# A change to a kernel

A Trainium2 kernel in raw Bass. Each change is traced through the code before it is run; then its result is given, and at the end why.

## The inputs

From the reference program:

~~~python
kernel_name = 'mk_seq_postln_d1_jaxref_r4_fd86f1'
_drawn_inputs = setup_inputs
def setup_inputs(seed: int=0):
    np.random.seed(seed)
    _w = jnp.asarray
    def _L0_attn_setup():
        import math
        import jax, jax.numpy as jnp
        import numpy as np
        N_HEADS = 16
        D_EMBED = 256
        key = jax.random.key(seed)
        ks = jax.random.split(key, 5)
        b, l, d = (2, 512, D_EMBED)
        return {'x': jax.random.normal(ks[0], (b, l, d), dtype=jnp.float32), 'w_in': jax.random.normal(ks[1], (3 * d, d), dtype=jnp.float32) * 0.02, 'b_in': jax.random.normal(ks[2], (3 * d,), dtype=jnp.float32) * 0.02, 'w_out': jax.random.normal(ks[3], (d, d), dtype=jnp.float32) * 0.02, 'b_out': jax.random.normal(ks[4], (d,), dtype=jnp.float32) * 0.02}
    _L0_attn_in = _L0_attn_setup()
    def _L0_ffn_setup():
        import jax, jax.numpy as jnp
        import numpy as np
        N_HEAD = 16
        N_ACTIVE = 4
        D_MODEL = 256
        D_ATTN = 64
        B = 4
        S = 512
        key = jax.random.key(seed)
        ks = jax.random.split(key, 6)
        sc = 1.0 / np.sqrt(D_MODEL).astype(np.float32)
        return {'x': jax.random.normal(ks[0], (B, S, D_MODEL), jnp.float32), 'Wq': jax.random.normal(ks[1], (D_MODEL, N_HEAD * D_ATTN), jnp.float32) * sc, 'bq': jnp.zeros((N_HEAD * D_ATTN,), jnp.float32), 'Wk': jax.random.normal(ks[2], (D_MODEL, N_HEAD * D_ATTN), jnp.float32) * sc, 'bk': jnp.zeros((N_HEAD * D_ATTN,), jnp.float32), 'Wv': jax.random.normal(ks[3], (D_MODEL, N_HEAD * D_ATTN), jnp.float32) * sc, 'bv': jnp.zeros((N_HEAD * D_ATTN,), jnp.float32), 'Wr': jax.random.normal(ks[4], (D_MODEL, N_HEAD), jnp.float32) * sc, 'br': jnp.zeros((N_HEAD,), jnp.float32), 'Wo': jax.random.normal(ks[5], (N_ACTIVE * D_ATTN, D_MODEL), jnp.float32) * (1.0 / np.sqrt(N_ACTIVE * D_ATTN).astype(np.float32)), 'bo': jnp.zeros((D_MODEL,), jnp.float32)}
    _L0_ffn_in = _L0_ffn_setup()
    _d = {'L0_attn_x': _L0_attn_in['x'], 'L0_attn_w_in': _L0_attn_in['w_in'], 'L0_attn_b_in': _L0_attn_in['b_in'], 'L0_attn_w_out': _L0_attn_in['w_out'], 'L0_attn_b_out': _L0_attn_in['b_out'], 'L0_ffn_Wq': _L0_ffn_in['Wq'], 'L0_ffn_bq': _L0_ffn_in['bq'], 'L0_ffn_Wk': _L0_ffn_in['Wk'], 'L0_ffn_bk': _L0_ffn_in['bk'], 'L0_ffn_Wv': _L0_ffn_in['Wv'], 'L0_ffn_bv': _L0_ffn_in['bv'], 'L0_ffn_Wr': _L0_ffn_in['Wr'], 'L0_ffn_br': _L0_ffn_in['br'], 'L0_ffn_Wo': _L0_ffn_in['Wo'], 'L0_ffn_bo': _L0_ffn_in['bo']}
    _x0 = _d['L0_attn_x']
    _d['L0_attn_x'] = jax.random.normal(jax.random.fold_in(jax.random.key(seed), 1), (4, 2048, 256), dtype=_x0.dtype)
    del _x0
    return _d
def setup_inputs(seed=0):
    import zlib
    import numpy as np
    out = dict(_drawn_inputs(seed))
    spreads = {'L0_ffn_bq': (0.0, 0.8),
     'L0_ffn_bk': (0.0, 0.8),
     'L0_ffn_bv': (0.0, 0.1),
     'L0_ffn_br': (0.0, 0.1),
     'L0_ffn_bo': (0.0, 0.1)}
    factors = {'L0_attn_b_in': 5.613}
    for name, (base, spread) in spreads.items():
        noise = np.random.default_rng([zlib.crc32(name.encode()), seed]).standard_normal(out[name].shape)
        drawn = base * np.exp(spread * noise) if base else spread * noise
        out[name] = jnp.asarray(drawn.astype(out[name].dtype))
    for name, factor in factors.items():
        out[name] = (out[name] * factor).astype(out[name].dtype)
    return out
~~~

## The kernel

This version passes the check below. Parts that the changes do not touch are left out, as marked.

~~~python
import concourse.bass as bass
from concourse import mybir
from collections import defaultdict
from contextlib import ExitStack
F32 = mybir.dt.float32
BF16 = mybir.dt.bfloat16
U32 = mybir.dt.uint32
I32 = mybir.dt.int32
ALU = mybir.AluOpType
ACT = mybir.ActivationFunctionType
AX = mybir.AxisListType
P = 128
B, L, D = 4, 2048, 256
NT = L // P
KC = D // P
CH = 512
NCH = L // CH
TPC = CH // P
AH, AD = 16, D // 16
GH = P // AD
FH, FD = 4, 64
NR = 16
LV = 3
Q_LEVEL = (0, 0, 0, 1, 1, 2)
K_LEVEL = (0, 1, 2, 0, 1, 0)
SK = len(Q_LEVEL) * AD
TILE = 1024
HALF = L // TILE
EPS = 1e-5
PAIRS = FH // 2
GROUPS = PAIRS * NCH
STEPS = L // P
P_SLOTS = 5
DVE_ADDS = (9, 11, 13, 15)
DVE_READS = (DVE_ADDS[0] - 1,) + DVE_ADDS
A_TILES = AH * NT * HALF
HEAD_TILES = NT * HALF
ROWS = AH * NT
ROW_SLOTS = 3
LOWS = 4
CHUNK_ROW = [ROWS - NT + (c + 1) * TPC - 1 for c in range(NCH)]
CHUNK_LAST = [A_TILES - HEAD_TILES + (c + 1) * TPC * HALF - 1 for c in range(NCH)]
RING = 8
BURST = 4
BURSTS = STEPS // BURST
AHEAD = 32
EARLY = 8
ROUNDS = {0: "TSSTSTSTVVVV", 12: "AASTAASTSATASTAAAVVAAVAV", 16: "STAASTAASTAASTAAAVAVAAVAAVAA"}
LEAD = "SAAAASAAAASAAAASAAAATTTTVVVV"
HALVES = ("VP", "FV", "OP", "FO")
PARTS = {"QP": 2, "KP": 2, "FK": 2, "FQ": 2, "VP": 4, "FV": 4, "OP": 4, "FO": 4, "D": 2}
GAP = 0.6
URGENT = ("M", "J", "AT", "OT", "OP", "OPh", "X1", "RT")
PATIENT = {k: 20 for k in ("QP", "KP", "VP", "XT", "FK", "FQ", "FV", "OP", "FO", "OT", "X1", "D", "R", "RT")}
PATIENT.update({"FK": 30, "FQ": 30})
NEAR = 12
def tile_of(j):
    hd, k = divmod(j, HEAD_TILES)
    return hd, k // 4 * 2 + k % 2, k % 4 // 2
def work_lists():
    main, late, scores, products, inputs, tiles, seam = [], [], [], [], [], [], []
    def place(units, start, span):
        return [(start + span * i / len(units), u) for i, u in enumerate(units)]
    chunks = range(NCH)
    first = [("XT", 0, 0)]
    for c in chunks:
        first += [("QP", 0, 0, c)] + [("XT", 0, c + 1)] * (c + 1 < NCH) + [("KP", 0, 0, c)]
    inputs += place(first, -3, 1)
    rest = [u for c in chunks for u in (("QP", 0, 1, c), ("KP", 0, 1, c), ("VP", 0, c))]
    for b in range(1, B):
        for c in chunks:
            rest += [("XT", b, c)] + [(kind, b, h, c) for h in range(2) for kind in ("QP", "KP")] + [("VP", b, c)]
    inputs += place(rest, -0.97, 0.9)
    tiles += place([("A", 0, j) for j in range(A_TILES)], -1, 1)
    near = AHEAD / A_TILES
    rounds = GROUPS * STEPS // BURST
    behind = STEPS // BURST
    def spot_of(r, part):
        b, k = divmod(r, rounds)
        if b == B:
            return B + (k + part) / rounds
        return b + near + (1 - near) * (k + part) / rounds
    for b in range(B):
        if b + 1 < B:
            tiles += place([("A", b + 1, j) for j in range(AHEAD)], b, near)
        later = [u for c in range(NCH) for u in (("FK", b, 1, c), ("FV", b, c))] + [("FQ", b, 1, 0)]
        late += [(spot_of(b * rounds + behind * (i + 1) / len(later), 0.0), u) for i, u in enumerate(later)]
        main += [(spot_of(b * rounds + behind * g - behind / 2, 0), ("FQ", b, g % PAIRS, g // PAIRS)) for g in range(2, GROUPS)]
    given = [AHEAD] * B
    for r in range(B * rounds + behind):
        b, k = divmod(r, rounds)
        if r < behind or b == B - 1 and k < behind:
            spots = LEAD
        elif b + 1 < B:
            spots = ROUNDS[16 if A_TILES - given[b] > 12 * (rounds - k) - EARLY else 12]
        else:
            spots = ROUNDS[0]
        take = {"S": r * BURST, "T": r * BURST - STEPS, "V": r * BURST - STEPS}
        for i, kind in enumerate(spots):
            spot = spot_of(r, i / len(spots))
            if kind == "A":
                if b + 1 < B and given[b] < A_TILES:
                    tiles.append((spot, ("A", b + 1, given[b])))
                    given[b] += 1
                continue
            n = take[kind]
            take[kind] += 1
            if not 0 <= n < B * GROUPS * STEPS:
                continue
            at, step = divmod(n, STEPS)
            if kind != "S" and b == B - 1 and k < behind:
                spot = b + near * (k + i / len(spots)) / behind
            elif kind == "S" and b == B - 1:
                lead = STEPS + BURST
                m = n - b * GROUPS * STEPS
                spot = spot_of(r - 1, i / len(spots)) if m >= lead else spot_of(b * rounds, behind * m / lead)
            unit = (kind, at // GROUPS, at % GROUPS, step)
            (products if kind == "V" else scores).append((spot, unit))
            if kind == "T" and step == 0:
                main += [(spot, (m,) + unit[1:3]) for m in ("M", "BC")[:1 + (unit[1] == B - 1)]]
            if kind == "V" and at:
                was = ((at - 1) // GROUPS, (at - 1) % GROUPS)
                main += [(spot, ("D",) + was)] * (step == 3) + [(spot, ("R",) + was)] * (step == 6)
                if at // GROUPS + 1 < B:
                    main += [(spot, ("FO", was[0], was[1] // PAIRS))] * (step == 9 and was[1] % PAIRS == 1)
                else:
                    main += [(spot, ("FO",) + divmod((at - 2) // PAIRS, NCH))] * (step == 2 and at % PAIRS == 1)
    for b in range(B - 1):
        tiles += [(b + 0.9999, ("A", b + 1, j)) for j in range(given[b], A_TILES)]
    spot_a = {t[1:]: spot for spot, t in tiles}
    for b in range(B):
        done = [spot_a[b, j] for j in CHUNK_LAST]
        seam += [(done[c], (kind, b, c)) for c, kind in ((0, "OT"), (0, "OP"), (0, "X1"), (1, "OT"), (1, "OP"))]
        seam += [(done[c], (kind, b, c)) for c, kind in ((2, "OT"), (2, "OP"), (1, "X1"))]
        rest = [("OT", b, 3), ("OP", b, 3), ("X1", b, 2), ("X1", b, 3), ("RT", b)]
        rest += [("FK", b, 0, c) for c in range(NCH)] + [("FQ", b, 0, 0)]
        seam += place(rest, max(b, done[3]), near)
    main += [(B + 0.99, ("D", B - 1, GROUPS - 1)), (B + 0.99, ("R", B - 1, GROUPS - 1)), (B + 0.99, ("FO", B - 1, NCH - 1))]
    for units in (main, late, scores, products, tiles):
        units.sort(key=lambda entry: entry[0])
    for units in (main, late, inputs, seam):
        whole, units[:] = list(units), []
        for spot, t in whole:
            parts = PARTS.get(t[0], 1)
            units += [(spot + i * GAP / A_TILES, ("part", i) + t if i + 1 < parts else t) for i in range(parts)]
    return [main, scores, products, inputs, tiles, late, seam]
def plan():
    lists = work_lists()
    engine, cost, needs, banks_of, reader, extra = {}, {}, {}, {}, {}, {}
    def unit(name, us, after, late=0.0):
        engine[name], cost[name], needs[name], extra[name] = name[0], us, list(after), late
    def fill(tag, us, banks, after, read_by):
        parts = PARTS.get(tag[0], 1)
        for i in range(parts):
            name = ("PE",) + (("part", i) if i + 1 < parts else ()) + tag
            unit(name, us / parts, after if i == 0 else [])
            banks_of[name] = 0
            if tag[0] in HALVES and i % 2 == 0:
                banks_of[name] = 1
                reader[name] = read_by if i else read_by[:1] + (tag[0] + "h",) + tag[1:]
            elif i == 0:
                banks_of[name], reader[name] = banks, read_by
    pe = lambda *t: ("PE",) + t
    act = lambda *t: ("ACT",) + t
    dve = lambda *t: ("DVE",) + t
    pool = lambda *t: ("POOL",) + t
    sp = lambda *t: ("SP",) + t
    nm = lambda k, b, c: ((dve if k == "OP" and (c + 1 == NCH or b + 1 == B and c) or k == "FO" and b + 1 == B else pool)("NM", k, b, c))
    r_done = lambda b, g: (pool if b + 1 < B else dve)("R", b, g)
    y_done = lambda k, b, c: pool("YA", k, b, c) if b + 1 < B else dve(k, b, c)
    jobs = [t for at, t in lists[3] if t[0] == "XT"]
    norms = []
    for b in range(B):
        norms += [("OP", b, 0)] + [("FO", b - 1, 2)] * (b > 0) + [("OP", b, c) for c in range(1, NCH)]
        norms += [("FO", b - 1, 3)] * (b > 0) + [("FO", b, 0), ("FO", b, 1)]
    norms += [("FO", B - 1, 2), ("FO", B - 1, 3)]
    for i, job in enumerate(jobs):
        b, c = job[1:]
        unit(sp("LX", b, c), 0.6, [pe(*jobs[i - 2])] if i >= 2 else [], 3.0 if i >= 2 else 9.0)
        fill(job, 1.07, 2, [sp("LX", b, c)], act(*job))
        free = []
        if b:
            free = [pe(k, b - 1, h, c) for k in ("QP", "KP") for h in range(2)] + [pe("VP", b - 1, c)]
        unit(act(*job), 1.02, [pe(*job)] + free)
        fill(("VP", b, c), 3.72, 2, [act(*job)], act("VP", b, c))
        unit(act("VPh", b, c), 0.6, [pe("part", 1, "VP", b, c)] + ([sp("SV", "VP", *jobs[i - 2][1:])] if i >= 2 else []))
        unit(act("VP", b, c), 0.6, [pe("VP", b, c), act("VPh", b, c)])
        unit(pool("VP", b, c), 2.45, [act("VP", b, c)])
        unit(sp("SV", "VP", b, c), 0.6, [pool("VP", b, c)], 2.5)
        unit(sp("LV", b, c), 0.6, [sp("SV", "VP", b, c)] + ([pe("OT", b - 1, c)] if b else []), 3.0)
    halves = [t[1:] for at, t in lists[3] if t[0] == "QP"]
    for i, half in enumerate(halves):
        for kind, eng in (("QP", act), ("KP", act)):
            t, two = (kind,) + half, (kind,) + halves[i - 2]
            fill(t, 1.85, 1, [act("XT", half[0], half[2])], eng(*t))
            split = dve if kind == "QP" and half[:2] == (0, 0) else pool
            was = dve if kind == "QP" and two[1:3] == (0, 0) else pool
            unit(eng(*t), 0.6, [pe(*t)] + ([was("LV", *two)] if i >= 2 else []))
            unit(split("LV", *t), 3.4 if split is pool else 2.5, [eng(*t)] + ([sp("SV", *two)] if i >= 2 else []))
            unit(sp("SV", *t), 0.6, [split("LV", *t)], 2.5)
    for b in range(B):
        for hd in range(AH):
            k = b * AH + hd - 2
            free = [pe("A", k // AH, (k % AH + 1) * HEAD_TILES - 1)] if k >= 0 else []
            for load, what in (("LQ", "QP"), ("LK", "KP")):
                after = [sp("SV", what, b, hd // GH, c) for c in range(NCH)]
                unit(sp(load, b, hd), 2.9, after + free + ([sp("LK", b, hd - 1)] if hd and load == "LQ" else []), 2.5)
        for j in range(A_TILES):
            fill(("A", b, j), 0.47, 2, [sp("LQ", b, j // HEAD_TILES), sp("LK", b, j // HEAD_TILES)] if j % HEAD_TILES == 0 else [], dve("A", b, j))
            hd, t, half = tile_of(j)
            k = b * ROWS + hd * NT + t
            free = [dve("A", b, j - 2)] if half else [act("A", *divmod(k - ROW_SLOTS, ROWS))] if k >= ROW_SLOTS else []
            unit(dve("A", b, j), 1.17, [pe("A", b, j)] + free)
            if half:
                unit(act("A", b, hd * NT + t), 1.98, [dve("A", b, j)])
        for c in range(NCH):
            join = dve if b + 1 == B and c + 1 == NCH else pool
            unit(dve("J", b, c), 0.6, [act("A", b, CHUNK_ROW[c])] + ([pool("AT", b - 1, c)] if b else []))
            unit(join("AT", b, c), 1.3 if join is dve else 2.2, [dve("J", b, c), sp("LV", b, c)])
            fill(("OT", b, c), 1.07, 2, [join("AT", b, c)], act("OT", b, c))
            unit(act("OT", b, c), 1.02, [pe("OT", b, c)] + ([pe("OP", b, c - 1)] if c else [pe("FO", b - 2, NCH - 1)] if b >= 2 else []))
            fill(("X1", b, c), 1.07, 2, [nm("OP", b, c)], act("X1", b, c))
            free = []
            if b:
                free = [pe(k, b - 1, p, c) for k in ("FK", "FQ") for p in range(PAIRS)] + [pe("FV", b - 1, c), dve("RT", b - 1, 0)]
                free += [pe("FO", b - 1, c)] if c + 1 < NCH else []
            unit(act("X1", b, c), 1.5, [pe("X1", b, c)] + free)
        unit(dve("RT", b, 0), 0.2, [act("X1", b, NCH - 1)])
        fill(("RT", b), 0.3, 1, [dve("RT", b, 0)], dve("RT", b, 1))
        unit(dve("RT", b, 1), 0.6, [pe("RT", b)])
        unit(act("RT", b), 0.5, [dve("RT", b, 1)])
        unit(dve("RT", b, 2), 2.5, [act("RT", b)])
        for part in range(3):
            unit(sp("LW", b, part), 4.3, [dve("RT", b, 2)], 2.5)
        for c in range(NCH):
            for p in range(PAIRS):
                free = [pe("T", b - 1, GROUPS - PAIRS + p, c * TPC + TPC - 1)] if b else []
                fill(("FK", b, p, c), 1.9, 1, [sp("LW", b, p)] + free, act("FK", b, p, c))
                unit(act("FK", b, p, c), 0.69, [pe("FK", b, p, c)])
                fill(("FQ", b, p, c), 1.9, 1, [sp("LW", b, p)], act("FQ", b, p, c))
                unit(act("FQ", b, p, c), 0.6, [pe("FQ", b, p, c)])
            free = [pe("V", b - 1, GROUPS - 1, c * TPC + TPC - 1)] if b else []
            fill(("FV", b, c), 3.72, 2, [sp("LW", b, 2)] + free, act("FV", b, c))
            unit(act("FVh", b, c), 0.6, [pe("part", 1, "FV", b, c)])
            unit(act("FV", b, c), 0.6, [pe("FV", b, c), act("FVh", b, c)])
            unit(pool("FV", b, c), 2.45, [act("FV", b, c)])
        for g in range(GROUPS):
            p, c = g % PAIRS, g // PAIRS
            one, two = [(k // GROUPS, k % GROUPS) if k >= 0 else None for k in (b * GROUPS + g - 1, b * GROUPS + g - 2)]
            for n in range(STEPS):
                t, at = (b, g, n), (b * GROUPS + g) * STEPS + n
                fill(("S",) + t, 0.86, 2, [act("FK", b, p, n % NCH), act("FQ", b, p, c)], dve("S", *t))
                unit(dve("S", *t), 1.165, [pe("S", *t)] + ([dve("M", *two)] if two and n == 0 else []))
                if b + 1 < B:
                    fill(("T",) + t, 1.17, 2, [act("M", b, g)] if n == 0 else [], act("T", *t))
                else:
                    fill(("T",) + t, 0.86, 2, [], dve("C", *t))
                after = [pe("T", *t)]
                if at >= P_SLOTS:
                    og, on = divmod(at - P_SLOTS, STEPS)
                    old = (og // GROUPS, og % GROUPS)
                    adder = dve("E", *old, max(on, DVE_ADDS[0])) if og + 1 == B * GROUPS and on in DVE_READS else None
                    after += [pe("V", *old, on), adder or pool("T", *old, max(on, 1))]
                if b + 1 == B:
                    unit(dve("C", *t), 1.2, after + [act("BC", b, g)])
                    after = [dve("C", *t)]
                unit(act("T", *t), 1.0, after)
                last = b * GROUPS + g + 1 == B * GROUPS
                if last and n in DVE_ADDS:
                    unit(dve("E", *t), 1.2, [act("T", *t), act("T", b, g, n - 1)] + ([pe("D", *one)] if n == DVE_ADDS[0] else []))
                elif n and not (last and n + 1 == DVE_ADDS[0]):
                    after = [act("T", *t), act("T", b, g, n - 1)]
                    unit(pool("T", *t), 2.34, after + ([pe("D", *two)] if two and n == 1 else []))
                unit(pe("V", *t), 0.89, [act("T", b, g, n - n % BURST + BURST - 1 if b + 1 < B else n | 1), pool("FV", b, n // TPC)])
                burst = BURST if b + 1 < B else STEPS
                banks_of[pe("V", *t)] = 1 if n % burst == 0 else 0
                if n % burst == 0:
                    reader[pe("V", *t)] = act("V", b, g, n // burst)
            unit(dve("M", b, g), 0.3, [dve("S", b, g, n) for n in range(STEPS)] + ([pool("M", *two)] if two else []))
            unit(pool("M", b, g), 1.0, [dve("M", b, g)] + ([pe("M", *one)] if one else []))
            fill(("M", b, g), 0.4, 1, [pool("M", b, g)], act("M", b, g))
            unit(act("M", b, g), 0.6, [pe("M", b, g)] + ([pe("T", *two, STEPS - 1)] if two else []))
            if b + 1 == B:
                fill(("BC", b, g), 0.6, 2, [act("M", b, g)], act("BC", b, g))
                unit(act("BC", b, g), 1.0, [pe("BC", b, g)] + ([dve("C", *two, STEPS - 1)] if two and two[0] == b else []))
                unit(act("V", b, g, 0), 0.5, [pe("V", b, g, STEPS - 1)] + ([r_done(*two)] if two else []))
            for q in range(BURSTS if b + 1 < B else 0):
                free = []
                if q == 0:
                    free = [r_done(*two)] if two else []
                else:
                    k = (b * GROUPS + g) * (BURSTS - 1) + q - 1 - 2
                    if k >= 0:
                        free = [pool("V", k // (BURSTS - 1) // GROUPS, k // (BURSTS - 1) % GROUPS, k % (BURSTS - 1) + 1)]
                unit(act("V", b, g, q), 0.5, [pe("V", b, g, q * BURST + BURST - 1)] + free)
                if q:
                    unit(pool("V", b, g, q), 1.2, [act("V", b, g, q), act("V", b, g, 0)])
            last = [n for n in range(1, STEPS) if pool("T", b, g, n) in engine][-1:]
            sums = [pool("T", b, g, last[0])] + ([dve("E", b, g, DVE_ADDS[-1])] if b * GROUPS + g + 1 == B * GROUPS else [])
            fill(("D", b, g), 1.85 * len(sums), 1, sums, dve("D", b, g))
            unit(dve("D", b, g), 0.2, [pe("D", b, g)] + ([pool("D", *one)] if one else []))
            unit(pool("D", b, g), 0.6, [dve("D", b, g)] + ([pe("R", *one)] if one else []))
            fill(("R", b, g), 0.75, 1, [pool("D", b, g)], (act if b + 1 < B else dve)("R", b, g))
            free = [pe("OP", b + 1, NCH - 1)] if b + 1 < B and c + 1 == NCH else []
# ... lines 305 to 347 left out
    def arrive(n, now):
        nonlocal queued
        if n[0] == "PE":
            pe_ready.add(n)
        else:
            ready[n[0]].append((n[1] not in URGENT and n[2] != "OP", now, rank[n], n))
            queued += n[0] == "DVE"
    def pick(count):
        pairs = [(i, i + 1) for i in range(0, RING - 1, 2)]
        if count == 2:
            whole = [q for q in pairs if free.issuperset(q)]
            whole += [(i, i + 1) for i in range(1, RING - 1, 2) if free.issuperset((i, i + 1))]
            return whole[0] if whole else None
        odd = [i for i in range(RING - 1, -1, -1) if i in free and not any(i in q and free.issuperset(q) for q in pairs)]
        return (odd or sorted(free))[:1]
    def start(n, now, us):
        running[n[0]] = n
        order[n[0]].append(n)
        events.append((now + us, 0, rank[n], n))
# ... lines 367 to 370 left out
    while True:
        if "PE" not in running:
            best = None
            for i, units in enumerate(lists):
                if at[i] < len(units):
                    spot, t = units[at[i]]
                    n = ("PE",) + t
                    if n in pe_ready and (not banks_of[n] or pick(banks_of[n])):
                        key = spot
                        if best is None or key < best[0]:
                            best = (key, i, n)
            kind = best and best[2][3 if best[2][1] == "part" else 1]
            if not queued and kind in PATIENT and at[4] < len(tiles):
                spot, t = tiles[at[4]]
                if pe(*t) in pe_ready and pick(2) and spot < best[0] + PATIENT[kind] / A_TILES:
                    best = (spot, 4, pe(*t))
            if best:
# ... lines 388 to 427 left out
def build(nc, x, w_in, b_in, w_out, b_out, wq, bq, wk, bk, wv, bv, wr, br, wo, bo, out):
    ctx = ExitStack()
    with ctx:
        sb = lambda name, shape, dt=F32: ctx.enter_context(nc.sbuf_tensor(name, shape, dt))
        sem = lambda name: ctx.enter_context(nc.semaphore(name))
        ctx.enter_context(nc.allow_non_contiguous_dma(reason="bias columns"))
        x1_dram = nc.dram_tensor("x1_rows", [B * NT, P, D], F32).ap()
        qk_dram = nc.dram_tensor("qk_levels", [B, 2, 2, LV, P, L], BF16).ap()
        v_dram = nc.dram_tensor("v_rows", [B, NCH, P, TPC * D], F32).ap()
# ... lines 437 to 471 left out
        def foT(c):
            return oT[:, :, :] if c + 1 == NCH else x1T[:, :, c * CH:(c + 1) * CH]
# ... lines 474 to 494 left out
        xT = flat(fq[:, :, :]).rearrange("p (s c n) -> p s c n", s=NCH, c=KC)
        levels = flat(fk[:, :, :])[:, 0:6 * CH].bitcast(BF16).rearrange("p (i s v n) -> p i s v n", i=2, s=2, v=LV)
        rest_pool = flat(fk[:, :, :])[:, 6 * CH:7 * CH]
        rest_dve = flat(fk[:, :, :])[:, 7 * CH:8 * CH]
# ... lines 499 to 507 left out
        ps = ctx.enter_context(nc.psum_tensor("ps", [P, 8, CH], F32))
        bank = lambda n: ps[:, n, :]
        def two_banks(at):
            return ps[:, at[0]:at[1] + 1:at[1] - at[0], :]
# ... lines 512 to 524 left out
        total_ready, att_ready = sem("total_ready"), sem("att_ready")
        o_ready, oT_ready = sem("o_ready"), sem("oT_ready")
        res_in = [sem("res_in_even"), sem("res_in_odd")]
        res_ready, y_half, y_ready, bn_ready = sem("res_ready"), sem("y_half"), sem("y_ready"), sem("bn_ready")
# ... lines 529 to 545 left out
        N_CONST = 5
        HEAD_DMAS = 12
        LEVEL_STEPS = 4
        BN_STEPS = 3
        NEWTON_STEPS = 5
        ROUTE_STEPS = 11
        QK_DMAS, V_DMAS = 4 * FH // PAIRS, 2 * FH
        order, held, freed, again, planned = plan()
        def filling(n):
            if n[1] == "part":
                return (n[3] + "h",) + n[4:] if n[3] in HALVES and n[2] == 1 else None
            return n[1:] if n in held and n[1] != "V" else None
# ... lines 558 to 574 left out
        for what in ("QP", "KP"):
            assert halves == [n[3:] for n in order["SP"] if n[1:3] == ("SV", what)]
            assert halves == [n[3:] for e in ("DVE", "POOL") for n in order[e] if n[1:3] == ("LV", what)]
        assert jobs == [n[1:] for n in order["ACT"] if n[1] == "XT"]
        assert [t[1:] for t in jobs] == [n[2:] for e in ("ACT", "POOL") for n in order[e] if n[1] == "VP"][:len(jobs)]
# ... lines 580 to 583 left out
        tile_no = lambda b, j: nth["DVE", "A", b, j]
# ... lines 585 to 602 left out
        read_by = {("ACT", "XT"): xT_ready, ("ACT", "KP"): k32_ready, ("DVE", "A"): min_ready, ("ACT", "OT"): oT_ready,
                   ("ACT", "X1"): x1T_ready, ("ACT", "FK"): fk_ready, ("ACT", "T"): probs_ready, ("ACT", "M"): frows_ready, ("ACT", "V"): part_ready,
                   ("ACT", "BC"): bc_ready, ("DVE", "C"): less_max,
                   ("ACT", "VPh"): v_half, ("ACT", "VP"): v_copied, ("ACT", "QP"): q32_ready, ("ACT", "FQ"): fq_ready, ("ACT", "FVh"): vals_half, ("ACT", "FV"): vals_copied,
                   ("DVE", "S"): smax_ready, ("DVE", "D"): frec_ready, ("DVE", "R"): foT_ready, ("ACT", "R"): r_copied}
        block = ctx.enter_context(nc.Block())
        @block.sync
        def _(sp):
# ... lines 611 to 615 left out
            def load_x(b, c):
                i = job_no[b, c]
                if i >= 2:
                    sp.wait_ge(filled, fill_no[jobs[i - 2]])
                sp.dma_start(x_rows[:, i % 2, :, :], x_chunks[b, c]).then_inc(x_in[i % 2], 16)
# ... lines 621 to 629 left out
            for n in order["SP"]:
# ... lines 631 to 634 left out
                elif kind == "SV" and at[0] == "VP":
# ... lines 636 to 638 left out
                    sp.dma_start(v_dram[b, c], v_new[:, i % 2, :, :].rearrange("p t d -> p (t d)")).then_inc(v_out[i % 2], 16)
                elif kind == "LV":
                    b, c = at
                    i = job_no[b, c]
# ... lines 643 to 665 left out
                elif kind == "LR":
                    what, b, c = at
                    i = norm_no[at]
                    if i >= 2:
                        old = norms[i - 2]
                        if old[1] + 1 < B:
                            sp.wait_ge(y_added, nth["POOL", "YA", *old])
                        else:
                            sp.wait_ge(y_ready, i - 1)
                    if what == "FO":
                        j = norm_no["OP", b, c]
                        sp.wait_ge(y_out[j % 2], (j // 2 + 1) * 16)
                    sp.dma_start(res[:, i % 2, :, :], (x_chunks if what == "OP" else x1_chunks)[b, c]
                                 ).then_inc(res_in[i % 2], 16)
                elif kind == "SY":
                    what, b, c = at
                    i = norm_no[at]
                    sp.wait_ge(n_ready[i % 2], i // 2 + 1)
                    sp.dma_start((x1_chunks if what == "OP" else out_chunks)[b, c], y[:, i % 2, :, :]
                                 ).then_inc(y_out[i % 2], 16)
                else:
                    b, part = at
                    cols = lambda w, i: w[:, bass.ds(i * FD, FD)].rearrange("(c p) n -> p c n", p=P)
                    if part == 0:
                        sp.wait_ge(rt, (b + 1) * ROUTE_STEPS)
                        if b:
                            sp.wait_ge(fk_ready, b * PAIRS * NCH)
                            sp.wait_ge(fq_ready, b * PAIRS * NCH)
                            sp.wait_ge(fv_ready, b * NCH)
                        heads = [sp.value_load(head_i[0:1, h:h + 1], min_val=0, max_val=NR - 1) for h in range(FH)]
                    if part < PAIRS:
                        for s, (w, bias) in ((1, (wk, bk)), (0, (wq, bq))):
                            for h in range(2 * part, 2 * part + 2):
                                half = (h % 2) * FD
                                sp.dma_start(wqk_sel[:, :, s, h * FD:(h + 1) * FD], cols(w, heads[h])
                                             ).then_inc(wqk_in[part], 16)
                                sp.dma_start(bqk_sel[half:half + FD, s, part:part + 1],
                                             bias[bass.ds(heads[h] * FD, FD)].rearrange("(p a) -> p a", a=1)
                                             ).then_inc(wqk_in[part], 16)
                    else:
                        for h, i in enumerate(heads):
                            sp.dma_start(wv_sel[:, :, h * FD:(h + 1) * FD], cols(wv, i)).then_inc(wv_in, 16)
                            sp.dma_start(bv_sel[:, h * FD:(h + 1) * FD],
                                         bv[bass.ds(i * FD, FD)].partition_broadcast(P)).then_inc(wv_in, 16)
            for i in range(2):
                sp.wait_ge(y_out[i], len(norms) // 2 * 16)
        def split_levels(eng, what, i, w32, rest, steps, done):
            level = lambda lv: levels[:, i % 2, what, lv, :]
            eng.wait_ge(done, i + 1)
            if i >= 2:
                eng.wait_ge(levels_out[what][i % 2], i // 2 * 16)
            if i:
                eng.wait_ge(steps, i * LEVEL_STEPS)
            eng.tensor_copy(level(0), w32).then_inc(steps, 1)
            eng.wait_ge(steps, i * LEVEL_STEPS + 1)
            eng.tensor_tensor(rest, w32, level(0), ALU.subtract).then_inc(steps, 1)
            eng.wait_ge(steps, i * LEVEL_STEPS + 2)
            eng.tensor_copy(level(1), rest).then_inc(steps, 1)
            eng.wait_ge(steps, i * LEVEL_STEPS + 3)
            eng.tensor_tensor(level(2), rest, level(1), ALU.subtract).then_inc(steps, 1)
        def scale_rows(eng, i, steps):
            s, done = i % 2, nth_norm[i] * NEWTON_STEPS
            r, v, n = rstd[:, s, :], var[:, s, :], newt[:, s, :]
            eng.wait_ge(bn_ready, (i + 1) * BN_STEPS)
            eng.tensor_scalar(v, mv[:, s, :, 1], EPS, None, ALU.add).then_inc(steps, 1)
            eng.wait_ge(rstd_ready, i + 1)
            eng.tensor_tensor(n, r, r, ALU.mult).then_inc(steps, 1)
            eng.wait_ge(steps, done + 2)
            eng.tensor_tensor(n, n, v, ALU.mult).then_inc(steps, 1)
            eng.wait_ge(steps, done + 3)
            eng.tensor_scalar(n, n, -0.5, 1.5, ALU.mult, ALU.add).then_inc(steps, 1)
            eng.wait_ge(steps, done + 4)
            eng.tensor_tensor(r, r, n, ALU.mult).then_inc(steps, 1)
            eng.wait_ge(steps, done + 5)
            for t in range(TPC):
                last = eng.tensor_scalar(y[:, s, t, :], y[:, s, t, :], mv[:, s, t, 0:1], rstd[:, s, t:t + 1],
                                         ALU.subtract, ALU.mult)
            last.then_inc(n_ready[s], 1)
        def chunk_sums(b, c):
            return esum[:, b % 2, c * TPC:(c + 1) * TPC, :].rearrange("p t a -> p (t a)")
        def chunk_att(c):
            return att[:, c * TPC:(c + 1) * TPC, :].rearrange("p t a -> p (t a)")
        def weigh_rows(eng, b, c):
            rows = vrows[:, c * TPC:(c + 1) * TPC, :].rearrange("p t (h i) -> p t h i", h=AH)
            eng.wait_ge(total_ready, b * NCH + c + 1)
            eng.tensor_tensor(chunk_att(c), chunk_att(c), chunk_sums(b, c), ALU.mult
                              ).then_inc(att_ready, 1)
            eng.wait_ge(att_ready, b * NCH + c + 1)
            eng.wait_ge(v_in[c], (b + 1) * 16)
            eng.tensor_tensor(rows, rows, att[:, c * TPC:(c + 1) * TPC, :].unsqueeze(3).to_broadcast(
                [P, TPC, AH, AD]), ALU.mult).then_inc(o_ready, 1)
        @block.gpsimd
        def _(pool):
            pool.memset(ident[:, :], 0.0).then_inc(const_made, 1)
            pool.memset(one[:, :], 1.0).then_inc(const_made, 1)
            pool.memset(eps[:, :], EPS).then_inc(const_made, 1)
            pool.memset(ones[:, :], 1.0).then_inc(const_made, 1)
            pool.memset(minus16[:, :], -1.0).then_inc(const_made, 1)
            pool.memset(flevels[:, :, :, :], 0.0).then_inc(const_made, 1)
            pool.wait_ge(const_made, 6)
            pool.affine_select(out=ident[:, :], in_=ident[:, :], compare_op=ALU.not_equal, fill=1.0, base=0,
                               pattern=[[-1, P]], channel_multiplier=1).then_inc(const_made, 1)
            pool.wait_ge(const_made, 7)
            pool.tensor_copy(ident16[:, :], ident[:, :]).then_inc(const_made, 1)
            for n in order["POOL"]:
                kind, at = n[1], n[2:]
                if kind == "LV":
                    what, b, h, c = at
                    i = half_no[b, h, c]
                    if what == "QP":
                        split_levels(pool, 0, i, q32[:, i % 2, :], rest_pool, q_split, q32_ready)
                    else:
                        split_levels(pool, 1, i, k32[:, i % 2, :], rest_pool, k_split, k32_ready)
                elif kind == "AT":
                    weigh_rows(pool, *at)
                elif kind == "RB":
                    i = norm_no[at]
                    bias = b_out_rows if at[0] == "OP" else bo_rows
                    pool.wait_ge(const_in, 16 * N_CONST)
                    pool.wait_ge(res_in[i % 2], (i // 2 + 1) * 16)
                    pool.tensor_tensor(res[:, i % 2, :, :], res[:, i % 2, :, :],
                                       bias[:, :].unsqueeze(1).to_broadcast([P, TPC, D]), ALU.add).then_inc(res_ready, 1)
                elif kind == "NM":
                    scale_rows(pool, norm_no[at], newt_pool)
                elif kind == "YA":
                    i = norm_no[at]
                    pool.wait_ge(res_ready, i + 1)
                    pool.wait_ge(y_half, i + 1)
                    pool.wait_ge(y_ready, i + 1)
                    pool.tensor_tensor(y[:, i % 2, :, :], y[:, i % 2, :, :], res[:, i % 2, :, :], ALU.add).then_inc(y_added, 1)
                elif kind == "VP":
                    i = job_no[at]
                    pool.wait_ge(v_half, i + 1)
                    pool.wait_ge(v_copied, i + 1)
                    pool.wait_ge(wT_read, 5)
                    pool.tensor_tensor(v_new[:, i % 2, :, :], v_new[:, i % 2, :, :],
                                       bv_rows[:, :].unsqueeze(1).to_broadcast([P, TPC, D]), ALU.add).then_inc(v_new_ready, 1)
                elif kind == "FV":
                    b, c = at
                    rows = vals[:, c * TPC:(c + 1) * TPC, :]
                    pool.wait_ge(vals_half, b * NCH + c + 1)
                    pool.wait_ge(vals_copied, b * NCH + c + 1)
                    pool.wait_ge(wv_in, (b + 1) * V_DMAS * 16)
                    pool.tensor_tensor(rows, rows, bv_sel[:, :].unsqueeze(1).to_broadcast([P, TPC, FH * FD]),
                                       ALU.add).then_inc(fv_ready, 1)
                elif kind == "M":
                    b, g = at
                    k = group_no(b, g)
                    level = lambda i: flevels[:, :, :, i]
                    top = fmax[:, g % 2, :, :]
                    pool.wait_ge(fmax_ready, k + 1)
                    if k:
                        pool.wait_ge(filled, fill_no["M", (k - 1) // GROUPS, (k - 1) % GROUPS])
                    pool.tensor_copy(level(0), top).then_inc(flevels_step, 1)
                    pool.wait_ge(flevels_step, k * 3 + 1)
                    pool.tensor_tensor(frest[:, :, :], top, level(0), ALU.subtract).then_inc(flevels_step, 1)
                    pool.wait_ge(flevels_step, k * 3 + 2)
                    pool.tensor_copy(level(1), frest[:, :, :]).then_inc(flevels_step, 1)
                    pool.wait_ge(flevels_step, k * 3 + 3)
                    pool.tensor_tensor(level(2), frest[:, :, :], level(1), ALU.subtract).then_inc(flevels_ready, 1)
                elif kind == "T":
                    b, g, s = at
                    k, slot, before = group_no(b, g), slot_of(b, g, s), slot_of(b, g, max(s, 1) - 1)
                    total = facc[:, g % 2, :]
                    pool.wait_ge(probs_ready, step_no(b, g, s))
                    if s == 1:
                        if k >= 2:
                            pool.wait_ge(filled, fill_no["D", (k - 2) // GROUPS, (k - 2) % GROUPS])
                        pool.tensor_tensor(total, probs[:, before, :], probs[:, slot, :], ALU.add).then_inc(facc_ready, 1)
                    else:
                        pool.wait_ge(facc_ready, nth[n] - 1)
# ... lines 837 to 860 left out
        def _(pe):
# ... lines 862 to 882 left out
            def pieces(kind, piece, count):
                parts = PARTS.get(kind, 1)
                return range(count * piece // parts, count * (piece + 1) // parts)
            def project_rows(kind, piece, banks, rowsT, w):
                for t in pieces(kind, piece, TPC):
                    for cc in range(KC):
                        last = pe.matmul(ps[:, banks[t // 2], (t % 2) * D:(t % 2 + 1) * D],
                                         rowsT[:, cc, t * P:(t + 1) * P], w[:, cc, :],
                                         start=(cc == 0), stop=(cc == KC - 1))
                if (t + 1) % 2 == 0:
                    last.then_inc(filled, 1)
            def transpose_rows(banks, rows):
                for cc in range(KC):
                    for t in range(TPC):
                        last = pe.transpose(ps[:, banks[cc], t * P:(t + 1) * P], rows[:, t, cc * P:(cc + 1) * P],
                                            ident[:, :])
                last.then_inc(filled, 1)
            def project(kind, piece, banks, wT, columns):
                for cc in pieces(kind, piece, KC):
                    last = pe.matmul(bank(banks[0]), wT(cc), columns(cc), start=(cc == 0), stop=(cc == KC - 1))
                if cc == KC - 1:
                    last.then_inc(filled, 1)
            for n in order["PE"]:
# ... lines 906 to 947 left out
                elif kind == "OT":
                    b, c = at
                    pe.wait_ge(o_ready, b * NCH + c + 1)
                    transpose_rows(banks, vrows[:, c * TPC:(c + 1) * TPC, :])
                elif kind == "OP":
# ... lines 953 to 959 left out
                elif kind == "RT":
# ... lines 961 to 966 left out
                    last.then_inc(filled, 1)
                elif kind in ("FK", "FQ"):
                    b, p, c = at
                    s = 1 if kind == "FK" else 0
                    pe.wait_ge(wqk_in[p], (b + 1) * QK_DMAS * 16)
                    project(kind, piece, banks, lambda cc: wqk_sel[:, cc, s, p * P:(p + 1) * P], lambda cc: x1T[:, cc, c * CH:(c + 1) * CH])
# ... lines 973 to 980 left out
                else:
# ... lines 982 to 984 left out
                    if kind == "S":
                        s = at[2]
                        qs, ks = c * CH + s // NCH * P, s % NCH * CH
                        if c == 0 and s < NCH:
                            pe.wait_ge(fk_ready, nth["ACT", "FK", b, pair, s])
                        if s == 0:
                            pe.wait_ge(fq_ready, nth["ACT", "FQ", b, pair, c])
                        for h, rows in two:
                            last = pe.matmul(bank(banks[h]), fq[rows, pair, qs:qs + P], fk[rows, pair, ks:ks + CH],
# ... lines 994 to 1054 left out
        def _(act):
            act.preload_act_table_set("natural_log_exp_and_others")
            act.wait_ge(const_made, 8)
            for n in order["ACT"]:
# ... lines 1059 to 1063 left out
                if kind == "A":
# ... lines 1065 to 1067 left out
                    if b >= 2 and r == 0:
                        act.wait_ge(o_ready, (b - 1) * NCH)
                    k = b * ROWS + r
                    row = scores[:, k % ROW_SLOTS, :]
# ... lines 1072 to 1100 left out
                elif kind == "X1":
                    b, c = at
                    if b:
                        act.wait_ge(filled, max([fill_no[k, b - 1, p, c] for k in ("FK", "FQ") for p in range(PAIRS)]
                                                + [fill_no["FV", b - 1, c]]))
                        if c + 1 < NCH:
# ... lines 1107 to 1112 left out
                elif kind == "RT":
                    b, = at
                    act.wait_ge(rt, b * ROUTE_STEPS + 3)
                    act.activation(route[:, NR:2 * NR], route[:, 0:NR], ACT.Exp, bias=route[:, 48:49],
                                   accum_out=route[:, 49:50]).then_inc(rt_e, 1)
                elif kind == "FK":
                    b, p, c = at
                    act.wait_ge(wqk_in[p], (b + 1) * QK_DMAS * 16)
# ... lines 1121 to 1126 left out
                    act.activation(fk[:, p, c * CH:(c + 1) * CH], bank(banks[0]), ACT.Identity,
                                   bias=bqk_sel[:, 1, p:p + 1]).then_inc(fk_ready, 1)
                elif kind == "FQ":
                    b, p, c = at
                    act.wait_ge(wqk_in[p], (b + 1) * QK_DMAS * 16)
# ... lines 1132 to 1223 left out
        def _(dve):
# ... lines 1225 to 1246 left out
            def row_stats(i, half):
                s = i % 2
                for r in (2 * half, 2 * half + 1):
                    last = dve.bn_stats(st[:, s, r, :], y[:, s, r, :])
                last.then_inc(bn_ready, 1)
                if half:
                    dve.wait_ge(bn_ready, i * BN_STEPS + 2)
                    for r in range(TPC):
                        last = dve.bn_aggr(mv[:, s, r, :], st[:, s, r, :])
                    last.then_inc(bn_ready, 1)
# ... lines 1257 to 1276 left out
            for n in order["DVE"]:
# ... lines 1278 to 1282 left out
                if kind == "A":
# ... lines 1284 to 1294 left out
                    dve.tensor_scalar(scores[:, k % ROW_SLOTS, half * TILE:(half + 1) * TILE].rearrange("p (a n) -> p a n", a=2),
                                      two_banks(banks), 1.0, first if half else None, ALU.mult, ALU.min,
                                      accum_out=lowest if half else first).then_inc(min_ready, 1)
                elif kind == "LV":
                    i = half_no[at[1:]]
                    split_levels(dve, 0, i, q32[:, i % 2, :], rest_dve, q_split, q32_ready)
                elif kind == "J":
                    b, c = at
                    dve.wait_ge(exp_done, max(row_no(k) for k in range(b * ROWS, b * ROWS + CHUNK_ROW[c] + 1)))
                    if b:
                        dve.wait_ge(o_ready, (b - 1) * NCH + c + 1)
                    dve.reciprocal(chunk_att(c), chunk_sums(b, c)).then_inc(total_ready, 1)
                elif kind == "AT":
                    weigh_rows(dve, *at)
                elif kind in ("OPh", "FOh"):
# ... lines 1310 to 1396 left out
_INS = ["x", "w_in", "b_in", "w_out", "b_out"]
_ALL = ["L0_attn_" + n for n in _INS] + ["L0_ffn_" + n for n in
                                         ("Wq", "bq", "Wk", "bk", "Wv", "bv", "Wr", "br", "Wo", "bo")]
def kernel(**inputs):
# ... lines 1401 to 1406 left out
    for name in _ALL:
        a = _np.ascontiguousarray(inputs[name])
        arrays[f"in_{name}"] = a
        args.append(nc.dram_tensor(f"in_{name}", a.shape, _mybir.dt.from_np(a.dtype), kind="ExternalInput").ap())
    out = nc.dram_tensor("out_rows", (B, L, D), _mybir.dt.float32, kind="ExternalOutput").ap()
# ... lines 1412 to 1415 left out
~~~

## The check

Each version is built for the chip and then run in the instruction-level simulator with its race detector on. The run must end, and the outputs must be finite and agree with the reference within bounds. A version can fail by a data race, a semaphore race, a deadlock, NaN or inf, wrong values, a read of memory that it has not written, or a refusal by the build. The simulator fills memory that was never written with NaN and refuses most reads of bytes that still belong to an earlier tile.

## Change 1, to the kernel above

~~~diff
--- before.py
+++ after.py
@@ -52,7 +52,7 @@
 GAP = 0.6
 URGENT = ("M", "J", "AT", "OT", "OP", "OPh", "X1", "RT")
 PATIENT = {k: 20 for k in ("QP", "KP", "VP", "XT", "FK", "FQ", "FV", "OP", "FO", "OT", "X1", "D", "R", "RT")}
-PATIENT.update({"FK": 30, "FQ": 30})
+PATIENT.update({"FK": 30, "FQ": 30, "V": 6})
 NEAR = 12
 def tile_of(j):
     hd, k = divmod(j, HEAD_TILES)
@@ -216,7 +216,7 @@
         for c in range(NCH):
             join = dve if b + 1 == B and c + 1 == NCH else pool
             unit(dve("J", b, c), 0.6, [act("A", b, CHUNK_ROW[c])] + ([pool("AT", b - 1, c)] if b else []))
-            unit(join("AT", b, c), 1.3 if join is dve else 2.2, [dve("J", b, c), sp("LV", b, c)])
+            unit(join("AT", b, c), 1.3 if join is dve else 2.2, [dve("J", b, c), sp("LV", b, c)] + ([pool("AT", b, c - 1)] if join is dve else []))
             fill(("OT", b, c), 1.07, 2, [join("AT", b, c)], act("OT", b, c))
             unit(act("OT", b, c), 1.02, [pe("OT", b, c)] + ([pe("OP", b, c - 1)] if c else [pe("FO", b - 2, NCH - 1)] if b >= 2 else []))
             fill(("X1", b, c), 1.07, 2, [nm("OP", b, c)], act("X1", b, c))
@@ -748,6 +748,8 @@
         def weigh_rows(eng, b, c):
             rows = vrows[:, c * TPC:(c + 1) * TPC, :].rearrange("p t (h i) -> p t h i", h=AH)
             eng.wait_ge(total_ready, b * NCH + c + 1)
+            if b + 1 == B and c + 1 == NCH:
+                eng.wait_ge(o_ready, b * NCH + c)
             eng.tensor_tensor(chunk_att(c), chunk_att(c), chunk_sums(b, c), ALU.mult
                               ).then_inc(att_ready, 1)
             eng.wait_ge(att_ready, b * NCH + c + 1)
~~~

### Trace

1. Hunks in order.
- `PATIENT` gains `"V": 6`. It is read only in the planner's PE choice and can move A tiles ahead of V units in `order["PE"]`. Ring banks and `fill_no` numbering follow.
- The planner's `unit(join("AT", b, c), ...)` gains `pool("AT", b, c - 1)` when `join is dve`. That holds only for b=3, c=3.
- `weigh_rows` gains `eng.wait_ge(o_ready, b * NCH + c)` for b=3, c=3. It adds no increment, buffer or shape.

2. Does the new wait have the right value? `o_ready` rises by one per `weigh_rows` call through `ALU.mult).then_inc(o_ready, 1)`. First call (0,0) leaves 1; (1,2), as the seventh chunk, leaves 7; (3,2) leaves 15. For (3,3) the wait is 3*4+3 = 15, so it asks for exactly the fifteen earlier calls, all on Pool, since `join` is DVE only for (3,3). The call's own increment gives 16. It does not wait on itself.

3. Could DVE block forever there? DVE needs Pool's AT(3,2). That needs `total_ready >= 15`, supplied by DVE's J(3,2), and `v_in[2] >= 64`, supplied by SP's LV(3,2). The question is whether J(3,2) might stand behind AT(3,3) in DVE's queue, or whether Pool's queue puts something before AT(3,2) that needs DVE work after AT(3,3). The new planner edge names `pool("AT", 3, 2)`, a unit that exists with engine POOL. DVE AT(3,3) starts in the plan only after that unit ends. That unit itself depends on `dve("J", b, c)` for c=2, and everything ahead of it in Pool's queue has already started. The wait and the planned order agree, so no cycle arises from this edge: AT(3,2) never depends on AT(3,3).

4. Two engines increment `att_ready` and `o_ready`; can a wait be met by the wrong increment? Pool at (3,2) waits `att_ready >= 15`. Without the wait, DVE's (3,3) increment might have stood in for Pool's. Now DVE's multiply follows `o_ready` 15, and Pool's increment to 15 follows its own `att_ready` wait. So DVE's increment from 15 to 16 comes after Pool has passed. PE's OT(3,2) waits `o_ready` 15; DVE's increment cannot help reach 15, because it starts only at 15. OT(3,3) waits 16 and needs DVE's. These counts stay ordered. `total_ready` is raised by DVE J alone, in queue order.

5. Now the `PATIENT` entry. `kind = best and best[2][3 if best[2][1] == "part" else 1]` gives "V" for `("PE", "V", b, g, n)`; V has no entry in `PARTS`. If DVE's list is empty, the head A tile is ready, `pick(2)` finds banks and its spot lies below V's spot plus 6/512, A goes first. Both lists still advance in their own order, so V bursts and tiles j each stay sequential.

6. Can an A tile inside a V burst spoil the burst's sum? A burst starts at n%4==0 with one bank; `banks_of` is 0 for the rest, and the bank is out of `free` until its ACT V reader. A takes banks only from `free`, hence different PSUM banks. The Trainium skill's PSUM page says `first_mm` clears bits only in the bank containing the output, so A's matmuls leave V's partial sums alone. `ROUNDS[12]` ends "VVAAVAV", so A between V units was already possible.

7. Can early A tiles starve V for ever? Each A is drained by `dve("A", b, j)`, whose needs are PE's A, the preceding tile and an ACT A row; none depends on V. Tiles are finite: 512 per batch. In batch 3 the tiles have already been placed by spot 3, so late V steps have little or nothing to yield to.

8. Do waits follow the reordered PE queue? `fill_no` and `nth` index the plan's order, as in `fill_no["D", ...]` and `tile_no = lambda b, j: nth["DVE", "A", b, j]`, so the counts are rebuilt. ACT's `o_ready >= (b-1)*NCH` at r=0 concerns AT of batch b-2, about a batch earlier than A(b); six tiles do not reach it. The printed asserts on `halves` and `jobs` concern QP, KP, XT and VP, whose spots lie before 0, with V no earlier than about 0. Lines 580 to 583 are not shown, nor are the A and V branches on PE.

9. No fault follows from the printed lines. The riskiest new point is DVE's blocking wait at (3,3); the planner's `[pool("AT", b, c - 1)]` closes it. A residual risk is some unseen wait or assert sensitive to the new PE order. The forecast is that the check passes.

Verdict before the run: it passes the check (chance of passing: 88 in 100).

### Result

The version passed the check. It also gave the right result on a Trainium2 chip.

## Why change 1 passed

A near version failed with a semaphore race:

~~~text
SemaphoreRace: DVE (I-35384) increments semaphore 133:att_ready from 15 to 16 and is not ordered after Pool (I-4973)'s wait for it >= 15, which can be met by Pool (I-4971) (incremented it to 15) and also by this update: on hardware the wait may pass after either.
~~~

From that version to this one:

~~~diff
--- before.py
+++ after.py
@@ -217,5 +217,5 @@
             join = dve if b + 1 == B and c + 1 == NCH else pool
             unit(dve("J", b, c), 0.6, [act("A", b, CHUNK_ROW[c])] + ([pool("AT", b - 1, c)] if b else []))
-            unit(join("AT", b, c), 1.3 if join is dve else 2.2, [dve("J", b, c), sp("LV", b, c)])
+            unit(join("AT", b, c), 1.3 if join is dve else 2.2, [dve("J", b, c), sp("LV", b, c)] + ([pool("AT", b, c - 1)] if join is dve else []))
             fill(("OT", b, c), 1.07, 2, [join("AT", b, c)], act("OT", b, c))
             unit(act("OT", b, c), 1.02, [pe("OT", b, c)] + ([pe("OP", b, c - 1)] if c else [pe("FO", b - 2, NCH - 1)] if b >= 2 else []))
@@ -749,4 +749,6 @@
             rows = vrows[:, c * TPC:(c + 1) * TPC, :].rearrange("p t (h i) -> p t h i", h=AH)
             eng.wait_ge(total_ready, b * NCH + c + 1)
+            if b + 1 == B and c + 1 == NCH:
+                eng.wait_ge(o_ready, b * NCH + c)
             eng.tensor_tensor(chunk_att(c), chunk_att(c), chunk_sums(b, c), ALU.mult
                               ).then_inc(att_ready, 1)
~~~

The weak place is `weigh_rows` for the last chunk (b=3, c=3). It is the one call that `join` gives to DVE, yet it shares `att_ready` and `o_ready` with fifteen Pool calls.

The near version lacks the planner edge and the wait. Its message has DVE I-35384 raising `att_ready` from 15 to 16, unordered after Pool I-4973's wait for 15; I-35384 is likely the first multiply of (3,3) and the wait that of (3,2). Were DVE's increment to come first, it could make the 15 and release Pool before Pool's own multiply had finished.

`eng.wait_ge(o_ready, b * NCH + c)` asks for 15, and Pool reaches 15 on `o_ready` only after passing its `att_ready` wait, so DVE's increment comes afterwards. `[pool("AT", b, c - 1)]` makes the planned queues agree with that blocking wait.

The rule behind the message: an increment must be ordered after a wait it could otherwise satisfy, or after the increments that the wait counted. The starting kernel has the same two engines and no such wait. What ordered them there was likely its planned queue order, through waits in lines not printed.

The trace in hindsight. Step 4 decided it: it derives that `o_ready` 15 follows Pool's `att_ready` wait. Step 2's values 1, 7, 15 and 16, step 3's 15 and 64, and step 5's 6/512 recount correctly.

Step 6 is false in "A burst starts at n%4==0": in batch 3 `burst` is `STEPS`, so n%16==0. Step 7 is false in "the preceding tile": the code needs `dve("A", b, j - 2)`. Neither changes the conclusion.

The pass settles, for the simulator, the doubt about unseen asserts and about waits under the new PE order. Step 8 left the A and V branches open because they are not printed.

To carry over. When one call of a helper moves to another engine while sharing counting semaphores with the rest, check that its increment is ordered after every wait that the other engine's matching increment should meet, or after the increments that the wait counts, and that the planned queues carry the same edge.
